# A change to a kernel

A Trainium2 kernel in raw Bass. Each change is traced through the code before it is run; then its result is given, and at the end why.

## The inputs

From the reference program:

~~~python
kernel_name = 'mk_prb_d1_jaxref_r8_c63ea5'
~~~

The reference program's inputs, by name, type and shape:

~~~text
L0_attn_x: float32 [4, 1024, 128]
L0_attn_W_attn: float32 [128, 384]
L0_attn_b_attn: float32 [384]
L0_attn_W_proj: float32 [128, 128]
L0_attn_b_proj: float32 [128]
L0_attn_score_gain: float32 []
L0_ffn_gate_w: float32 [128, 8]
L0_ffn_gate_b: float32 [8]
L0_ffn_w1: float32 [8, 128, 256]
L0_ffn_b1: float32 [8, 256]
L0_ffn_w2: float32 [8, 128, 256]
L0_ffn_b2: float32 [8, 256]
L0_ffn_wg: float32 [8, 256, 256]
L0_ffn_bg: float32 [8, 256]
L0_ffn_w3: float32 [8, 256, 128]
L0_ffn_b3: float32 [8, 128]
~~~

## The kernel

This version passes the check below. Parts that the changes do not touch are left out, as marked.

~~~python
from contextlib import ExitStack
import concourse.bass as bass
from concourse import mybir
F32 = mybir.dt.float32
BF16 = mybir.dt.bfloat16
I32 = mybir.dt.int32
ALU = mybir.AluOpType
ACT = mybir.ActivationFunctionType
AX = mybir.AxisListType.X
P = 128
LN_EPS = 1e-5
SMALL = 1e-6
HUGE = 1e30
HALF = 512
TERMS_Q = (0, 0, 1, 1, 0, 2)
TERMS_K = (0, 1, 0, 1, 2, 0)
VW = 10
SUM_R, SUM_U = 8, 9
def wait(engine, semaphore, value):
    if isinstance(value, int) and value <= 0:
        return
    engine.wait_ge(semaphore, value)
def layer_kernel(nc, x, w_attn, b_attn, w_proj, b_proj, score_gain, gate_w, gate_b,
                 w1, b1, w2, b2, wg, bg, w3, b3, out):
    B, T, C = x.shape
    E, _, F = w1.shape
    H = 16
    D = C // H
    N = B * T
    NT = N // P
    TB = T // P
    assert C == P and D == 8 and F == 2 * P
    TOPK = 2
    NX = -(-(N * TOPK + E * (P - 1)) // P)
    NX += -NX % 4
    NQ = B * H // 4
    CH = T // HALF
    STEPS = [(c, j) for c in range(CH) for j in range(TB) if P * j < HALF * (c + 1)]
    NS = len(STEPS)
    NH = 2 * NS
    LOW = [max(0, P * j - HALF * c) for c, j in STEPS]
    DIAG = [P * j >= HALF * c for c, j in STEPS]
    ND = 2 * sum(DIAG)
    masks_to = lambda y: y // NH * ND + sum(DIAG[z // 2] for z in range(y % NH + 1))
    PIECES, MCOLS = [], TB - 1
# ... lines 46 to 61 left out
    NP = len(PIECES)
    ENDS = [max(k for k in range(NS) if STEPS[k][0] == c) for c in range(CH)]
    LAST = [2 * max(k for k in range(NS) if STEPS[k][0] == c) + 1 for c in range(CH)]
    PLAN = ["V", "VA", "V", "V", "V", "VA", "V", "VA", "V", "A", "V", "", "A", "", "V", "",
            "V", "VA", "V", "VA", "V", "VA", "V", "VA"]
    PIECE_OF = [(h, e) for h in range(NH) for e in PLAN[h]]
    assert len(PIECE_OF) == NP
    R_POOL = {1, 3, 5, 7, 8, 10, 12, 14, 17, 19, 21, 23}
    RLAG, AVLAG = 2, 5
    NU, NW = 8, 8
    NSLOT, NPB = 5, 2
    QUAD_SLOTS = -(-4 * NS // NSLOT) * NSLOT
    slot_of = lambda n: n % (4 * NS) % NSLOT
    def slot_free(n):
        q, k = divmod(n, 4 * NS)
        v = q * QUAD_SLOTS + k - NSLOT
        return v // QUAD_SLOTS * 4 * NS + min(v % QUAD_SLOTS + 1, 4 * NS)
    def pieces_done(m, engine):
        q, k = divmod(m, NP)
        return q * sum(e == engine for _, e in PIECE_OF) + sum(e == engine for _, e in PIECE_OF[:k + 1])
    MID = NQ // 2 - 1
    def by_pool(i, y):
        at = i if y >= 0 or not isinstance(i, int) else i - 1
        if isinstance(at, int) and (at == MID or at == 0 and y % (2 * NH) < 2 * NH - RLAG):
            return False
        return y % NH in R_POOL
    ROUTE_M, ROUTE_PLACES, ROUTE_STEPS = 13, 30, 33
    ctx = ExitStack()
    with ctx:
        def sb(name, shape, dt=F32):
            return ctx.enter_context(nc.sbuf_tensor(name, shape, dt))
        def sem(name):
            return ctx.enter_context(nc.semaphore(name))
        def dram(name, shape, dt=F32):
            return nc.dram_tensor(name, shape, dt, kind="Internal").ap()
# ... lines 97 to 102 left out
        ident = sb("ident", [P, P])
        tri = sb("earlier", [P, P])
        ones = sb("ones", [P, P])
        causal = sb("causal", [P, P])
# ... lines 107 to 110 left out
        wa = sb("wa", [P, 3 * C])
        wgate = sb("wgate", [P, E])
# ... lines 113 to 115 left out
        bv = sb("bv", [1, C])
# ... lines 117 to 120 left out
        xn = sb("xn", [P, NT, C])
        logit = sb("logit", [P, NT, E])
# ... lines 123 to 126 left out
        msum = sb("msum", [P, NQ, 4, MCOLS])
        weights = ExitStack()
        w12, wgs, w3s, b12, bgs, b3s = [weights.enter_context(nc.sbuf_tensor(name, shape, F32)) for name, shape in (
            ("w12", [P, E, 2 * F]), ("wgs", [P, E, 2, F]), ("w3s", [P, E, 2, C]),
            ("b12", [P, E, 2 * F]), ("bgs", [P, E, F]), ("b3s", [P, E, C]))]
        weights.close()
        xr = sb("xr", [P, NT, C])
        gat = sb("gat", [P, 2, NT, C])
        sb("rest_of_weights", [P, E * (7 * F + 3 * C) - 3 * NT * C])
        bank = [ctx.enter_context(nc.psum_tensor(f"bank{i}", [P, 2, HALF], F32)) for i in range(4)]
        c_pool, c_vec = sem("constants_pool"), sem("constants_vec")
        w_in, w_ffn = sem("small_weights_in"), sem("ffn_weights_in")
        x_in, w_late = sem("x_in"), sem("late_weights_in")
        s_gain = sem("gain_sign")
        ln_v, ln_s = sem("ln_vector"), sem("ln_sqrt")
        xnb_ready, tr_done, xnT_ready = sem("xnb_ready"), sem("xn_transposed"), sem("xnT_ready")
        q_mm, k_mm, v_mm, g_mm = sem("q_mm"), sem("k_mm"), sem("v_mm"), sem("gate_mm")
        qk_f = sem("qk_float_ready")
        v_ev, lg_ev, k_mean, m_mm = sem("v_evacuated"), sem("logits_evacuated"), sem("k_mean"), sem("k_mean_mm")
        part_a, part_v = sem("part_rounded"), sem("part_rest")
        part_out, v_out = sem("parts_stored"), sem("v_stored")
        route, r_mm, r_exp = sem("route"), sem("route_mm"), sem("route_exp")
        z_out, xs_out = sem("xs_zeroed"), sem("xs_scattered")
        qk_in = [sem("quad_in0"), sem("quad_in1")]
        s_ready, u_ready, w_done, w_mask = sem("scores_ready"), sem("u_ready"), sem("w_done"), sem("w_masked")
        r_ready = [sem(f"r_ready{i}") for i in range(NW)]
        r_used, u_used = sem("r_used"), sem("u_used")
# ... lines 154 to 161 left out
        fin_in, fin_v, ms_t, rec_out = sem("final_in"), sem("final_vec"), sem("ms_transposed"), sem("rec_stored")
        y_in, yn_ready, proj = [sem("y_in0"), sem("y_in1")], sem("yn_ready"), sem("proj")
        gathered, res_half, res_out = sem("gathered"), sem("result_half"), sem("result_out")
        phase = ExitStack()
        def tmp(name, shape, dt=F32):
            return phase.enter_context(nc.sbuf_tensor(name, shape, dt))
        x_t = tmp("x_t", [P, NT, C])
        st = tmp("st", [P, NT, 6])
        mv = tmp("mv", [P, NT, 2])
        lnw = tmp("lnw", [P, 5, NT])
        xnb = tmp("xnb", [P, TB, C])
        xnT = tmp("xnT", [P, T])
        qkf = tmp("qkf", [P, 2, B, T])
        ksum = tmp("ksum", [P, 2])
        rest = tmp("rest", [P, 2, T])
        parts = tmp("parts", [P, 2, 3, T], BF16)
        vb = tmp("vb", [P, 4, TB, 4, VW])
        rt = [tmp(f"rt{i}", [P, NT, E]) for i in range(6)]
        rs = tmp("rs", [P, 12, NT])
        rx = tmp("rx", [P, NX + 4, E])
# ... lines 182 to 185 left out
        QS = [tmp(f"QS{i}", [P, 2, T], BF16) for i in range(2)]
        KS = [tmp(f"KS{i}", [P, 4, T], BF16) for i in range(2)]
        VS = [tmp(f"VS{i}", [P, TB, 4, VW]) for i in range(2)]
        yq = [tmp(f"yq{i}", [P, CH, HALF]) for i in range(2)]
        junk = [tmp(f"junk{i}", [P, HALF], BF16) for i in range(NPB)]
        OPERANDS = 2 * (T + 2 * T + TB * 4 * VW + T) + NPB * HALF // 2
        U = [tmp(f"U{i}", [P, 2, HALF]) for i in range(NU)]
        W = [tmp(f"W{i}", [P, 2, HALF]) for i in range(NW)]
        phase.close()
        phase.enter_context(nc.sbuf_tensor("operands_of_B", [P, OPERANDS], F32))
        xt = [tmp(f"xt{i}", [P, C]) for i in range(2)]
        xT = [tmp(f"xT{i}", [P, C]) for i in range(2)]
        xb = [tmp(f"xb{i}", [P, 2 * F]) for i in range(2)]
        zb = [tmp(f"zb{i}", [P, F]) for i in range(2)]
        zT = [tmp(f"zT{i}", [P, 2, P]) for i in range(2)]
        gb = [tmp(f"gb{i}", [P, F]) for i in range(2)]
        sg = [tmp(f"sg{i}", [P, F]) for i in range(2)]
# ... lines 203 to 213 left out
        flat = [bk[:, :, :].rearrange("p a n -> p (a n)") for bk in bank]
# ... lines 215 to 217 left out
        def rows_of(ap, n):
            return ap.to_broadcast([P, n])
        score = lambda n: bank[slot_of(n) // 2][:, slot_of(n) % 2, :]
        piece = lambda m: bank[2 + m % NPB][:, 1, :]
        def wait_pieces(engine):
            for e in "VA":
                engine.wait_ge(p_used[e], pieces_done(NP * NQ - 1, e))
        def experts(engine, t):
            at = 4 * (t - 1) if not isinstance(t, int) or t else 0
            return nc.values_load_multi_w_load_instructions(
                te[0:1, at:at + 8] if isinstance(at, int) else te[0:1, bass.ds(at, 8)], engines=[engine],
                min_val=0, max_val=E - 1, skip_runtime_bounds_check_because="te is a minimum with E - 1")[1]
        block = ctx.enter_context(nc.Block())
        @block.sync
        def _(sp):
# ... lines 233 to 250 left out
            def load_quad(q, par):
                for r in range(2):
                    for k in range(len(TERMS_Q)):
                        rows = slice(64 * r + D * k, 64 * r + D * (k + 1))
                        sp.dma_start(QS[par][rows, :, :], qk_q[0, q, r, TERMS_Q[k]]).then_inc(qk_in[par], 16)
                        sp.dma_start(KS[par][rows, r::2, :], qk_q[1, q, r, TERMS_K[k]]).then_inc(qk_in[par], 16)
                sp.dma_start(VS[par][:, :, :, :].rearrange("p t g n -> p t (g n)"), v_d[q]).then_inc(qk_in[par], 16)
            def store_quad(q, i, par):
                sp.wait_ge(acc_ev, (q + 1) * CH)
                for g in range(4):
                    sp.dma_start(acc_q[q, g], yq[par][32 * g:32 * g + VW, :, :].rearrange("p c n -> p (c n)"),
                                 ).then_inc(y_out[par], 16)
            sp.wait_ge(part_out, 16 * 2 * B + 1)
            sp.wait_ge(v_out, 16 * 4 * B + 1)
            sp.wait_ge(route, ROUTE_STEPS)
            sp.wait_ge(c_vec, 8)
# ... lines 267 to 271 left out
                sp.dma_start(wgs[:, e, :, :], wg[e].rearrange("(k p) n -> p k n", p=P)).then_inc(w_ffn, 16)
                sp.dma_start(w3s[:, e, :, :], w3[e].rearrange("(k p) n -> p k n", p=P)).then_inc(w_ffn, 16)
                sp.dma_start(b12[:, e, 0:F], rows_of(b1[e:e + 1], F)).then_inc(w_ffn, 16)
                sp.dma_start(b12[:, e, F:2 * F], rows_of(b2[e:e + 1], F)).then_inc(w_ffn, 16)
                sp.dma_start(bgs[:, e, :], rows_of(bg[e:e + 1], F)).then_inc(w_ffn, 16)
                sp.dma_start(b3s[:, e, :], rows_of(b3[e:e + 1], C)).then_inc(w_ffn, 16)
            with sp.Fori(0, NQ // 2 - 1) as i:
                for par in range(2):
                    store_quad(i * 2 + par, i, par)
                    sp.wait_ge(u_used, (i * 2 + (par + 1)) * NH)
                    load_quad(i * 2 + (par + 2), par)
            sp.wait_ge(xs_out, 16 * 2 * NT)
            sp.wait_ge(u_used, MID * 2 * NH)
            xs_t = xs_d.rearrange("(k p) c -> k p c", p=P)
            def ffn_sp(i, par):
                wait(sp, f["tx"], i - 1)
                sp.dma_start(xt[par][:, :], xs_t[i]).then_inc(fx[par], 16)
            for i in range(2):
                ffn_sp(i, i)
            with sp.Fori(1, NX // 2) as t:
                for par in range(2):
                    ffn_sp(t * 2 + par, par)
            for par in range(2):
                sp.wait_ge(fy[par], 16 * NX // 2)
            sp.dma_start(xr[:, :, :], x_v).then_inc(fin_in, 16)
            for par in range(2):
                store_quad(NQ - 2 + par, NQ // 2 - 1, par)
            for par in range(2):
                sp.wait_ge(y_out[par], 16 * 4 * NQ // 2)
            wait_pieces(sp)
            sp.dma_start(sums[:, 0, :], acc_d[:, SUM_R, :]).then_inc(fin_in, 16)
# ... lines 303 to 320 left out
        def _(pool):
            pool.memset(ident[:, :], 0.0).then_inc(c_pool, 1)
            pool.memset(tri[:, :], 0.0).then_inc(c_pool, 1)
            pool.memset(ones[:, :], 1.0).then_inc(c_pool, 1)
            pool.wait_ge(c_pool, 3)
            pool.affine_select(out=ident[:, :], in_=ident[:, :], compare_op=ALU.not_equal, fill=1.0, base=0,
                               pattern=[[-1, P]], channel_multiplier=1).then_inc(c_pool, 1)
# ... lines 328 to 331 left out
            pool.iota(iota8[:, :], [[1, E]], base=-E, channel_multiplier=0,
                      allow_small_or_imprecise_dtypes=True).then_inc(c_pool, 1)
            pool.iota(iota_t[:, :], [[P, NT]], base=0, channel_multiplier=0,
                      allow_small_or_imprecise_dtypes=True).then_inc(c_pool, 1)
            pool.iota(iota_x[:, :], [[1, NX + 4]], base=-1, channel_multiplier=0,
                      allow_small_or_imprecise_dtypes=True).then_inc(c_pool, 1)
            pool.wait_ge(c_pool, 9)
            with pool.Fori(0, B) as b:
                for n in range(2):
                    for s in range(2):
                        pool.wait_ge(part_a, b * 6 + (2 * n + s + 1))
                        pool.tensor_tensor(gate_p[:, 2 * n + s:2 * n + s + 1], usel[:, 0:1], usel[:, 0:1], ALU.mult)
                        full = rest[:, s, :] if n else qkf[:, s, bass.ds(b, 1), :].rearrange("p a t -> p (a t)")
                        pool.tensor_tensor(rest[:, s, :], full, parts[:, s, n, :], ALU.subtract).then_inc(part_v, 1)
            places = [(k, t) for t in range(NT) for k in range(TOPK)]
            def scatter(x):
                if x == 0:
                    pool.wait_ge(z_out, 16 * 4)
                    pool.wait_ge(route, ROUTE_STEPS)
                for k, t in places[x * len(places) // (2 * NH):(x + 1) * len(places) // (2 * NH)]:
                    pool.indirect_dma_start(xs_d, bass.IndirectOffsetOnAxis(pos[:, k, t:t + 1], 0),
                                            xn[:, t, :], None).then_inc(xs_out, 16)
            def gather(x):
                if x == 0:
                    for par in range(2):
                        pool.wait_ge(fy[par], 16 * NX // 2)
                for k, t in places[x * len(places) // (2 * NH):(x + 1) * len(places) // (2 * NH)]:
                    pool.indirect_dma_start(gat[:, k, t, :], None, ys_d,
                                            bass.IndirectOffsetOnAxis(pos[:, k, t:t + 1], 0)).then_inc(gathered, 16)
            def attention_pool(i, first, drain, move=None):
                for x in range(2 * NH):
                    if move:
                        move(x)
                    if not drain and DIAG[x % NH // 2]:
                        pool.wait_ge(w_done, i * (4 * NH) + 2 * (x + 1))
                        pool.tensor_tensor(W[x % NW][:, :, 0:P], W[x % NW][:, :, 0:P],
                                           causal[:, :].unsqueeze(1).to_broadcast([P, 2, P]),
                                           ALU.mult).then_inc(w_mask, 1)
                    y = x - 1
                    if (y < 0 and first) or (y >= 0 and drain) or not by_pool(i, y):
                        continue
                    w = HALF - LOW[y % NH // 2]
                    if DIAG[y % NH // 2]:
                        pool.wait_ge(w_mask, i * (2 * ND) + masks_to(y))
                    else:
                        pool.wait_ge(w_done, i * (4 * NH) + 2 * (y + 1))
                    pool.tensor_tensor(W[y % NW][:, :, 0:w], W[y % NW][:, :, 0:w], W[y % NW][:, :, 0:w],
                                       ALU.mult).then_inc(r_ready[y % NW], 1)
            attention_pool(0, True, False, scatter)
            with pool.Fori(1, MID) as i:
# ... lines 382 to 386 left out
        def _(act):
            act.dma_start(wa[:, :], w_attn).then_inc(w_in, 16)
            act.dma_start(gain[:, :], rows_of(score_gain, 1)).then_inc(w_in, 16)
            act.dma_start(bq[:, :], b_attn[0:C].rearrange("(p a) -> p a", a=1)).then_inc(w_in, 16)
            act.dma_start(bv[:, :], row(b_attn[2 * C:3 * C])).then_inc(w_in, 16)
            act.dma_start(wgate[:, :], gate_w).then_inc(w_in, 16)
            act.dma_start(bgate[:, :], rows_of(row(gate_b), E)).then_inc(w_late, 16)
            act.dma_start(wp[:, :], w_proj).then_inc(w_late, 16)
            act.dma_start(bp[:, :], rows_of(row(b_proj), C)).then_inc(w_late, 16)
            act.wait_ge(ln_v, 2 * B + 1)
            act.activation(lnw[:, 1, :], lnw[:, 0, :], ACT.Sqrt).then_inc(ln_s, 1)
            act.wait_ge(w_in, 16 * 5)
            act.activation(gsign[:, 0:1], gain[:, :], ACT.Sign).then_inc(s_gain, 1)
            act.activation(gsign[:, 1:2], gain[:, :], ACT.Abs).then_inc(s_gain, 1)
            act.wait_ge(s_gain, 1)
            act.activation(bq_s[:, :], bq[:, :], ACT.Copy, scale=gsign[:, 0:1]).then_inc(s_gain, 1)
            act.wait_ge(s_gain, 3)
            with act.Fori(0, B) as b:
                act.wait_ge(ln_v, b + (2 * B + 8))
                act.copy(xnb[:, :, :], xn[:, bass.ts(b, TB), :]).then_inc(xnb_ready, 1)
                act.wait_ge(tr_done, b + 1)
                act.activation(xnT[:, :], flat[0], ACT.Identity, accum_out=ksum[:, 0:1]).then_inc(xnT_ready, 1)
                act.wait_ge(m_mm, b + 1)
                act.activation(ksum[:, 1:2], bank[0][:, 1, 0:1], ACT.Copy, scale=-1.0 / T).then_inc(k_mean, 1)
                act.wait_ge(k_mm, b + 1)
                act.wait_ge(k_mean, b + 1)
                act.activation(qkf[:, 1, bass.ds(b, 1), :].rearrange("p a t -> p (a t)"), flat[2], ACT.Identity,
                               bias=ksum[:, 1:2]).then_inc(qk_f, 1)
                act.wait_ge(q_mm, b + 1)
                act.activation(qkf[:, 0, bass.ds(b, 1), :].rearrange("p a t -> p (a t)"), flat[1], ACT.Identity,
                               scale=gsign[:, 0:1], bias=bq_s[:, 0:1]).then_inc(qk_f, 1)
                act.wait_ge(g_mm, b + 1)
                act.copy(logit[:, bass.ts(b, TB), :].rearrange("p t e -> p (t e)"),
                         bank[3][:, 1, 0:TB * E]).then_inc(lg_ev, 1)
                act.wait_ge(v_mm, b + 1)
                act.wait_ge(v_out, b * 64 + 1)
                for half, b_v in enumerate((bank[3], bank[0])):
                    for hq in range(4):
                        heads = b_v[:, 0, :].rearrange("p (t q g d) -> p q t g d", q=4, g=4, d=D)[:, hq]
                        last = act.copy(vb[:, hq, half * TB // 2:(half + 1) * TB // 2, :, 0:D], heads)
                last.then_inc(v_ev, 1)
            with act.Fori(0, B) as b:
                act.wait_ge(part_out, b * 32 + 1)
                for n in range(3):
                    for s in range(2):
                        if n:
                            act.wait_ge(part_v, b * 4 + (2 * n - 1 + s))
                        full = rest[:, s, :] if n else qkf[:, s, bass.ds(b, 1), :].rearrange("p a t -> p (a t)")
                        act.copy(parts[:, s, n, :], full).then_inc(part_a, 1)
            act.wait_ge(route, ROUTE_PLACES)
            act.activation(rs[:, 5, :], rs[:, 4, :], ACT.Exp).then_inc(r_exp, 1)
            def attention_act(i, first, drain):
                for x in range(2 * NH):
                    par, h = divmod(x, NH)
                    if not drain:
                        w = HALF - LOW[h // 2]
                        wait(act, u_used, i * (2 * NH) + (x - NU + 1))
                        for r in range(2):
                            act.wait_ge(s_ready, i * (4 * NH) + (2 * x + r + 1))
# ... lines 446 to 472 left out
            def msum_at(q, g, col):
                return msum[:, q, g, col:col + 1] if isinstance(q, int) else msum[:, bass.ds(q, 1), g, col]
# ... lines 475 to 479 left out
            def ffn_act(i, par, lo, hi):
# ... lines 481 to 496 left out
                if lo >= 4 and hi > -4:
                    act.wait_ge(f["ts"], i - 3)
                    wait(act, f["my"], i - 5)
                    act.copy(sT[par][:, :, :].rearrange("p a n -> p (a n)"), bank[2][:, 0, 0:F]).then_inc(f["cs"], 1)
            for i in range(8):
                ffn_act(i, i % 2, i, 1)
# ... lines 503 to 509 left out
            attention_act(MID, True, False)
            attention_act(MID + 1, False, True)
        @block.tensor
        def _(pe):
            pe.wait_ge(c_pool, 9)
            pe.wait_ge(w_in, 16 * 5)
            with pe.Fori(0, B) as b:
                pe.wait_ge(xnb_ready, b + 1)
                for t in range(TB):
                    last = pe.transpose(flat[0][:, t * P:(t + 1) * P], xnb[:, t, :], ident[:, :])
                last.then_inc(tr_done, 1)
                pe.wait_ge(xnT_ready, b + 1)
                pe.matmul(bank[0][:, 1, 0:1], wa[:, C:2 * C], ksum[:, 0:1],
                          start=True, stop=True).then_inc(m_mm, 1)
                for s, done in ((1, k_mm), (0, q_mm)):
                    for c in range(CH):
                        last = pe.matmul(bank[1 + s][:, c, :], wa[:, s * C:(s + 1) * C],
                                         xnT[:, c * HALF:(c + 1) * HALF], start=True, stop=True)
                    last.then_inc(done, 1)
                for t in range(TB):
                    last = pe.matmul(bank[3][:, 1, t * E:(t + 1) * E], xnT[:, t * P:(t + 1) * P], wgate[:, :],
                                     start=True, stop=True)
                last.then_inc(g_mm, 1)
                for t in range(TB):
                    to = bank[0 if t >= TB // 2 else 3][:, 0, t * P % HALF:t * P % HALF + P]
                    pe.matmul(to, xnT[:, t * P:(t + 1) * P], wa[:, 2 * C:3 * C], start=True, stop=False)
                    last = pe.matmul(to, ones[0:1, :], bv[:, :], start=False, stop=True)
                last.then_inc(v_mm, 1)
            pe.wait_ge(v_ev, B)
            pe.wait_ge(route, ROUTE_M)
            m_all = rt[4][:, :, :].rearrange("p t e -> p (t e)")
            pe.matmul(bank[3][:, 0, 0:NT * E], tri[:, :], m_all, start=True, stop=True).then_inc(r_mm, 1)
            pe.matmul(bank[3][:, 1, 0:NT * E], ones[:, :], m_all, start=True, stop=True).then_inc(r_mm, 1)
            def attention_pe(i, first, drain):
                for x in range(2 * NH):
                    par, h = divmod(x, NH)
                    if not drain:
                        c, j = STEPS[h // 2]
                        lo, p = LOW[h // 2], h % 2
                        if h == 0:
                            pe.wait_ge(qk_in[par], (i + 1) * (16 * 25))
                        for r in range(2):
                            wait(pe, w_done, i * (4 * NH) + slot_free(2 * x + r))
                            pe.matmul(score(2 * x + r)[:, 0:HALF - lo], KS[par][:, 2 * p + r, P * j:P * (j + 1)],
                                      QS[par][:, p, HALF * c + lo:HALF * (c + 1)], start=True, stop=True).then_inc(s_ready, 1)
                    for m, (at_h, e) in enumerate(PIECE_OF):
                        if not drain and at_h == h:
                            before = PIECE_OF[m - NPB][1]
                            wait(pe, p_used[before], i * pieces_done(2 * NP - 1, before)
                                 + pieces_done(par * NP + m - NPB, before))
                            at = 0
                            for g, n, k, w, _ in PIECES[m]:
                                last = pe.matmul(piece(m)[:, at:at + w], QS[par][:, g // 2, P * n:P * (n + 1)],
                                                 KS[par][:, g, k:k + w], start=True, stop=True)
                                at += w
                            last.then_inc(p_ready, 1)
                    y, z = x - AVLAG, x - AVLAG - 1
                    has_r = not ((y < 0 and first) or (y >= 0 and drain))
                    has_u = not ((z < 0 and first) or (z >= 0 and drain))
                    if has_r:
                        pe.wait_ge(r_ready[y % NW], i * (2 * NH // NW) + (y // NW + 1))
                    if has_u and z % NH not in LAST:
                        average(z, U[z % NU], True).then_inc(u_used, 1)
                    if has_r:
                        if STEPS[y % NH // 2][1] == 0 and y % 2 == 0:
                            wait(pe, acc_ev, i * (2 * CH) + (y // NH * CH + STEPS[y % NH // 2][0]))
                        average(y, W[y % NW], False).then_inc(r_used, 1)
                        if y % NH in LAST:
                            average(y, U[y % NU], True).then_inc(u_used, 1)
            def average(y, src, of_u):
                c, j = STEPS[y % NH // 2]
                lo = LOW[y % NH // 2]
                for r in range(2):
                    g = y % 2 * 2 + r
                    last = pe.matmul(bank[3][32 * g:32 * g + VW, 0, lo:HALF],
                                     usel[:, :] if of_u else VS[y // NH % 2][:, j, g, :], src[:, r, 0:HALF - lo],
                                     start=(j == 0 and not of_u), stop=(y % NH // 2 in ENDS and of_u),
                                     skip_group_check=True)
                return last
            pe.wait_ge(route, ROUTE_STEPS)
            attention_pe(0, True, False)
            with pe.Fori(1, MID) as i:
                attention_pe(i, False, False)
            attention_pe(MID, False, True)
            for e in "VA":
                pe.wait_ge(p_used[e], MID * pieces_done(2 * NP - 1, e))
            pe.wait_ge(w_done, MID * 4 * NH)
            pe.wait_ge(w_ffn, 16 * 8 * E)
            def ffn_pe(i, t, par, lo, hi, expert):
                o = 1 - par
                if hi > 0:
                    pe.wait_ge(fx[par], (t + 1) * 16)
                    wait(pe, f["cx"], i)
                    pe.transpose(bank[0][:, 0, 0:P], xt[par][:, :], ident[:, :]).then_inc(f["tx"], 1)
                if lo >= 1 and hi > -1:
                    e = expert(1)
# ... lines 606 to 671 left out
        def _(vec):
            vec.memset(usel[:, :], 0.0).then_inc(c_vec, 1)
            vec.memset(msum[:, :, :, :], 0.0).then_inc(c_vec, 1)
            vec.memset(vb[:, :, :, :, :], 0.0).then_inc(c_vec, 1)
            vec.wait_ge(c_vec, 3)
            vec.memset(usel[:, SUM_U:SUM_U + 1], 1.0).then_inc(c_vec, 1)
            vec.memset(vb[:, :, :, :, SUM_R], 1.0).then_inc(v_out, 1)
            vec.memset(gate_v[:, :], 0.0).then_inc(part_out, 1)
            with vec.Fori(0, B) as b:
                tile = lambda t: bass.ds(b * TB + t, 1)
                vec.wait_ge(x_in, b * 16 + 16)
                for t in range(TB):
                    last = vec.bn_stats(st[:, tile(t), :].rearrange("p a c -> p (a c)"),
                                        x_t[:, tile(t), :].rearrange("p a c -> p (a c)"))
                last.then_inc(ln_v, 1)
                vec.wait_ge(ln_v, b * 2 + 1)
                vec.memset(gate_v[:, :], 0.0)
                for t in range(TB):
                    last = vec.bn_aggr(mv[:, tile(t), :].rearrange("p a c -> p (a c)"),
                                       st[:, tile(t), :].rearrange("p a c -> p (a c)"))
                last.then_inc(ln_v, 1)
            vec.wait_ge(ln_v, 2 * B)
            vec.tensor_scalar(lnw[:, 0, :], mv[:, :, 1], LN_EPS, None, ALU.add).then_inc(ln_v, 1)
            vec.wait_ge(ln_s, 1)
            vec.reciprocal(lnw[:, 2, :], lnw[:, 1, :]).then_inc(ln_v, 1)
            vec.wait_ge(ln_v, 2 * B + 2)
            vec.tensor_tensor(lnw[:, 3, :], lnw[:, 0, :], lnw[:, 2, :], ALU.mult).then_inc(ln_v, 1)
            vec.wait_ge(ln_v, 2 * B + 3)
            vec.tensor_tensor(lnw[:, 4, :], lnw[:, 3, :], lnw[:, 1, :], ALU.add).then_inc(ln_v, 1)
# ... lines 701 to 715 left out
            def chain(*instructions):
                steps[0] += 1
                instructions[-1].then_inc(route, 1)
                vec.wait_ge(route, steps[0])
# ... lines 720 to 767 left out
                  vec.tensor_scalar(te[:, :], rxs[:, :], float(E - 1), None, ALU.min))
            chain(*[vec.tensor_tensor(to, rt[3][:, :, :], chosen[:, :, :], ALU.mult)
                    for to, chosen in ((rt[0][:, :, :], rt[2]), (rt[1][:, :, :], rt[5]))])
            chain(*[vec.tensor_reduce(rs[:, 7 + k, :], rt[k][:, :, :], AX, ALU.add) for k in range(TOPK)])
            chain(vec.tensor_copy(pos[:, :, :], rs[:, 7:9, :]))
            assert steps[0] == ROUTE_PLACES, steps
            vec.wait_ge(r_exp, 1)
            chain(vec.tensor_scalar(rs[:, 6, :], rs[:, 5, :], 1.0, None, ALU.add))
            chain(vec.reciprocal(prob[:, :, 0], rs[:, 6, :]))
            chain(vec.tensor_tensor(prob[:, :, 1], rs[:, 5, :], prob[:, :, 0], ALU.mult))
            assert steps[0] == ROUTE_STEPS, steps
            def attention_vec(i):
                for x in range(2 * NH):
                    par, h = divmod(x, NH)
                    for m, (at_h, e) in enumerate(PIECE_OF):
                        if at_h == h and e == "V":
                            q = i * 2 + par
                            vec.wait_ge(p_ready, q * NP + (m + 1))
                            at = 0
                            for g, n, k, w, col in PIECES[m]:
                                to = msum[:, q, g, col:col + 1] if isinstance(q, int) else msum[:, bass.ds(q, 1), g, col]
                                last = vec.tensor_scalar(junk[m % NPB][:, at:at + w], piece(m)[:, at:at + w], 0.0, None,
                                                         ALU.max, ALU.add, accum_out=to)
                                at += w
                            last.then_inc(p_used["V"], 1)
                    w = HALF - LOW[h // 2]
                    wait(vec, r_used, i * (2 * NH) + (x - NW + 1))
                    for r in range(2):
                        vec.wait_ge(u_ready, i * (4 * NH) + (2 * x + r + 1))
                        vec.scalar_tensor_tensor(W[x % NW][:, r, 0:w], score(2 * x + r)[:, 0:w], 0.0,
                                                 U[x % NU][:, r, 0:w], ALU.max, ALU.mult).then_inc(w_done, 1)
            vec.wait_ge(part_out, 16 * 2 * B + 1)
            vec.wait_ge(v_out, 16 * 4 * B + 1)
            for par in range(2):
                vec.memset(QS[par][:, :, :], 0.0).then_inc(c_vec, 1)
                vec.memset(KS[par][:, :, :], 0.0).then_inc(c_vec, 1)
            attention_vec(0)
            with vec.Fori(1, MID) as i:
                attention_vec(i)
            vec.wait_ge(w_ffn, 16 * 8 * E)
            def ffn_vec(i, t, par, lo, hi, expert):
                o = 1 - par
                if lo >= 1 and hi > -1:
                    e = expert(1)
                    vec.wait_ge(f["mx"], i)
                    vec.tensor_tensor(xb[o][:, :], bank[0][:, 1, :], b12[:, bass.ds(e, 1), :].rearrange("p a n -> p (a n)"),
                                      ALU.add).then_inc(f["bx"], 1)
                    vec.wait_ge(f["bx"], i)
                    wait(vec, f["tz"], i - 2)
                    vec.tensor_tensor(zb[o][:, :], xb[o][:, 0:F], xb[o][:, F:2 * F], ALU.mult).then_inc(f["z"], 1)
                if lo >= 3 and hi > -3:
                    e = expert(3)
                    vec.wait_ge(f["mg"], i - 2)
                    wait(vec, f["sl"], i - 4)
                    vec.tensor_tensor(gb[o][:, :], bank[1][:, 1, 0:F], bgs[:, bass.ds(e, 1), :].rearrange("p a n -> p (a n)"),
                                      ALU.add).then_inc(f["bg"], 1)
                if lo >= 5:
                    e = expert(5)
                    vec.wait_ge(f["my"], i - 4)
                    wait(vec, fy[o], (t + (par - 7) // 2 + 1) * 16)
                    vec.tensor_tensor(yb[o][:, :], bank[2][:, 1, 0:C], b3s[:, bass.ds(e, 1), :].rearrange("p a n -> p (a n)"),
                                      ALU.add).then_inc(f["by"], 1)
# ... lines 830 to 835 left out
                    ffn_vec(t * 4 + k, t * 2 + k // 2, k % 2, 9, 1, lambda back: es[k - back + 5])
            es = experts(mybir.EngineType.DVE, NX // 4)
            for i in range(NX, NX + 5):
                ffn_vec(i, i // 2, i % 2, 9, NX - i, lambda back: es[min(i - NX - back + 5, 7)])
            for par in range(2):
                vec.wait_ge(fy[par], 16 * NX // 2)
            attention_vec(MID)
            vec.wait_ge(s_gain, 2)
            vec.reciprocal(gsign[:, 2:3], gsign[:, 1:2]).then_inc(s_gain, 1)
            wait_pieces(vec)
            by_n = msum[:, :, :, :].rearrange("p q g n -> p n (q g)")
            cut = MCOLS - (TB - 1)
            vec.memset(mrow[:, TB - 1, :], 0.0)
# ... lines 849 to 852 left out
            n64 = B * H
            vec.tensor_tensor(fw[:, 1, :], sums[:, 1, :], flat[3][0:n64, :], ALU.add).then_inc(fin_v, 1)
            vec.wait_ge(fin_v, 1)
            vec.tensor_scalar(fw[:, 2, :], fw[:, 1, :], 2.0 / T, SMALL, ALU.mult, ALU.add).then_inc(fin_v, 1)
            vec.wait_ge(fin_v, 2)
            vec.wait_ge(s_gain, 4)
            vec.tensor_scalar(fw[:, 1, :], fw[:, 2, :], gsign[0:n64, 2:3], None, ALU.mult).then_inc(fin_v, 1)
            vec.wait_ge(fin_v, 3)
            vec.tensor_tensor(fw[:, 2, :], fw[:, 1, :], fw[:, 1, :], ALU.mult).then_inc(fin_v, 1)
# ... lines 862 to 884 left out
_INS = ["L0_attn_x", "L0_attn_W_attn", "L0_attn_b_attn", "L0_attn_W_proj", "L0_attn_b_proj", "L0_attn_score_gain",
        "L0_ffn_gate_w", "L0_ffn_gate_b", "L0_ffn_w1", "L0_ffn_b1", "L0_ffn_w2", "L0_ffn_b2", "L0_ffn_wg",
        "L0_ffn_bg", "L0_ffn_w3", "L0_ffn_b3"]
def kernel(**inputs):
# ... lines 889 to 893 left out
    for name in _INS:
# ... lines 895 to 898 left out
        args.append(nc.dram_tensor("in_" + name, a.shape, mybir.dt.from_np(a.dtype), kind="ExternalInput").ap())
    shape = np.asarray(inputs["L0_attn_x"]).shape
    args.append(nc.dram_tensor("out", shape, F32, kind="ExternalOutput").ap())
# ... lines 902 to 905 left out
~~~

## The check

Each version is built for the chip and then run in the instruction-level simulator with its race detector on. The run must end, and the outputs must be finite and agree with the reference within bounds. A version can fail by a data race, a semaphore race, a deadlock, NaN or inf, wrong values, a read of memory that it has not written, or a refusal by the build. The simulator fills memory that was never written with NaN and refuses most reads of bytes that still belong to an earlier tile.

## Change 1, to the kernel above

~~~diff
--- before.py
+++ after.py
@@ -130,9 +130,15 @@
             ("w12", [P, E, 2 * F]), ("wgs", [P, E, 2, F]), ("w3s", [P, E, 2, C]),
             ("b12", [P, E, 2 * F]), ("bgs", [P, E, F]), ("b3s", [P, E, C]))]
         weights.close()
+        x_t, xnT_all = [weights.enter_context(nc.sbuf_tensor(name, shape, F32)) for name, shape in (
+            ("x_t", [P, NT, C]), ("xnT_all", [P, B, T]))]
+        xnb = [weights.enter_context(nc.sbuf_tensor(f"xnb{i}", [P, TB, C], F32)) for i in range(2)]
+        xnT = [weights.enter_context(nc.sbuf_tensor(f"xnT{i}", [P, T], F32)) for i in range(2)]
+        weights.close()
         xr = sb("xr", [P, NT, C])
         gat = sb("gat", [P, 2, NT, C])
         sb("rest_of_weights", [P, E * (7 * F + 3 * C) - 3 * NT * C])
+        xt = [sb(f"xt{i}", [P, C]) for i in range(2)]
         bank = [ctx.enter_context(nc.psum_tensor(f"bank{i}", [P, 2, HALF], F32)) for i in range(4)]
         c_pool, c_vec = sem("constants_pool"), sem("constants_vec")
         w_in, w_ffn = sem("small_weights_in"), sem("ffn_weights_in")
@@ -140,6 +146,7 @@
         s_gain = sem("gain_sign")
         ln_v, ln_s = sem("ln_vector"), sem("ln_sqrt")
         xnb_ready, tr_done, xnT_ready = sem("xnb_ready"), sem("xn_transposed"), sem("xnT_ready")
+        xnT_kept = sem("xnT_kept")
         q_mm, k_mm, v_mm, g_mm = sem("q_mm"), sem("k_mm"), sem("v_mm"), sem("gate_mm")
         qk_f = sem("qk_float_ready")
         v_ev, lg_ev, k_mean, m_mm = sem("v_evacuated"), sem("logits_evacuated"), sem("k_mean"), sem("k_mean_mm")
@@ -165,14 +172,12 @@
         phase = ExitStack()
         def tmp(name, shape, dt=F32):
             return phase.enter_context(nc.sbuf_tensor(name, shape, dt))
-        x_t = tmp("x_t", [P, NT, C])
         st = tmp("st", [P, NT, 6])
         mv = tmp("mv", [P, NT, 2])
         lnw = tmp("lnw", [P, 5, NT])
-        xnb = tmp("xnb", [P, TB, C])
-        xnT = tmp("xnT", [P, T])
         qkf = tmp("qkf", [P, 2, B, T])
-        ksum = tmp("ksum", [P, 2])
+        ksum = tmp("ksum", [P, B])
+        k_off = tmp("k_off", [P, 1])
         rest = tmp("rest", [P, 2, T])
         parts = tmp("parts", [P, 2, 3, T], BF16)
         vb = tmp("vb", [P, 4, TB, 4, VW])
@@ -193,7 +198,6 @@
         W = [tmp(f"W{i}", [P, 2, HALF]) for i in range(NW)]
         phase.close()
         phase.enter_context(nc.sbuf_tensor("operands_of_B", [P, OPERANDS], F32))
-        xt = [tmp(f"xt{i}", [P, C]) for i in range(2)]
         xT = [tmp(f"xT{i}", [P, C]) for i in range(2)]
         xb = [tmp(f"xb{i}", [P, 2 * F]) for i in range(2)]
         zb = [tmp(f"zb{i}", [P, F]) for i in range(2)]
@@ -275,22 +279,26 @@
                 sp.dma_start(b12[:, e, F:2 * F], rows_of(b2[e:e + 1], F)).then_inc(w_ffn, 16)
                 sp.dma_start(bgs[:, e, :], rows_of(bg[e:e + 1], F)).then_inc(w_ffn, 16)
                 sp.dma_start(b3s[:, e, :], rows_of(b3[e:e + 1], C)).then_inc(w_ffn, 16)
-            with sp.Fori(0, NQ // 2 - 1) as i:
+            def next_quad(i, par):
+                store_quad(i * 2 + par, i, par)
+                sp.wait_ge(u_used, i * (2 * NH) + (par + 1) * NH)
+                load_quad(i * 2 + (par + 2), par)
+            with sp.Fori(0, MID - 1) as i:
                 for par in range(2):
-                    store_quad(i * 2 + par, i, par)
-                    sp.wait_ge(u_used, (i * 2 + (par + 1)) * NH)
-                    load_quad(i * 2 + (par + 2), par)
+                    next_quad(i, par)
+            next_quad(MID - 1, 0)
             sp.wait_ge(xs_out, 16 * 2 * NT)
-            sp.wait_ge(u_used, MID * 2 * NH)
             xs_t = xs_d.rearrange("(k p) c -> k p c", p=P)
             def ffn_sp(i, par):
                 wait(sp, f["tx"], i - 1)
                 sp.dma_start(xt[par][:, :], xs_t[i]).then_inc(fx[par], 16)
             for i in range(2):
                 ffn_sp(i, i)
+            store_quad(2 * MID - 1, MID - 1, 1)
             with sp.Fori(1, NX // 2) as t:
                 for par in range(2):
                     ffn_sp(t * 2 + par, par)
+            load_quad(NQ - 1, 1)
             for par in range(2):
                 sp.wait_ge(fy[par], 16 * NX // 2)
             sp.dma_start(xr[:, :, :], x_v).then_inc(fin_in, 16)
@@ -336,7 +344,7 @@
             pool.iota(iota_x[:, :], [[1, NX + 4]], base=-1, channel_multiplier=0,
                       allow_small_or_imprecise_dtypes=True).then_inc(c_pool, 1)
             pool.wait_ge(c_pool, 9)
-            with pool.Fori(0, B) as b:
+            with pool.Fori(0, B // 2) as b:
                 for n in range(2):
                     for s in range(2):
                         pool.wait_ge(part_a, b * 6 + (2 * n + s + 1))
@@ -362,7 +370,7 @@
                 for x in range(2 * NH):
                     if move:
                         move(x)
-                    if not drain and DIAG[x % NH // 2]:
+                    if not drain and not move and DIAG[x % NH // 2]:
                         pool.wait_ge(w_done, i * (4 * NH) + 2 * (x + 1))
                         pool.tensor_tensor(W[x % NW][:, :, 0:P], W[x % NW][:, :, 0:P],
                                            causal[:, :].unsqueeze(1).to_broadcast([P, 2, P]),
@@ -401,30 +409,40 @@
             act.wait_ge(s_gain, 1)
             act.activation(bq_s[:, :], bq[:, :], ACT.Copy, scale=gsign[:, 0:1]).then_inc(s_gain, 1)
             act.wait_ge(s_gain, 3)
+            with act.Fori(0, B // 2) as i:
+                for par in range(2):
+                    act.wait_ge(ln_v, i * 2 + (2 * B + 8 + par))
+                    act.copy(xnb[par][:, :, :], xn[:, bass.ds(i * 2 * TB + par * TB, TB), :]).then_inc(xnb_ready, 1)
+                for par in range(2):
+                    act.wait_ge(tr_done, i * 2 + par + 1)
+                    act.activation(xnT[par][:, :], flat[par], ACT.Identity,
+                                   accum_out=ksum[:, bass.ds(i * 2 + par, 1)]).then_inc(xnT_ready, 1)
+                for par in range(2):
+                    act.wait_ge(g_mm, i * 2 + par + 1)
+                    act.copy(logit[:, bass.ds(i * 2 * TB + par * TB, TB), :].rearrange("p t e -> p (t e)"),
+                             bank[par][:, 0, 0:TB * E]).then_inc(lg_ev, 1)
+                for par in range(2):
+                    act.wait_ge(xnT_ready, i * 2 + par + 1)
+                    act.copy(xnT_all[:, bass.ds(i * 2 + par, 1), :].rearrange("p a t -> p (a t)"),
+                             xnT[par][:, :]).then_inc(xnT_kept, 1)
+                for par in range(2):
+                    act.wait_ge(v_mm, i * 2 + par + 1)
+                    act.wait_ge(v_out, i * 128 + par * 64 + 1)
+                    for hq in range(4):
+                        heads = flat[2 + par].rearrange("p (t q g d) -> p q t g d", q=4, g=4, d=D)[:, hq]
+                        last = act.copy(vb[:, hq, :, :, 0:D], heads)
+                    last.then_inc(v_ev, 1)
             with act.Fori(0, B) as b:
-                act.wait_ge(ln_v, b + (2 * B + 8))
-                act.copy(xnb[:, :, :], xn[:, bass.ts(b, TB), :]).then_inc(xnb_ready, 1)
-                act.wait_ge(tr_done, b + 1)
-                act.activation(xnT[:, :], flat[0], ACT.Identity, accum_out=ksum[:, 0:1]).then_inc(xnT_ready, 1)
                 act.wait_ge(m_mm, b + 1)
-                act.activation(ksum[:, 1:2], bank[0][:, 1, 0:1], ACT.Copy, scale=-1.0 / T).then_inc(k_mean, 1)
+                act.activation(k_off[:, :], bank[2][:, 0, 0:1], ACT.Copy, scale=-1.0 / T).then_inc(k_mean, 1)
                 act.wait_ge(k_mm, b + 1)
                 act.wait_ge(k_mean, b + 1)
-                act.activation(qkf[:, 1, bass.ds(b, 1), :].rearrange("p a t -> p (a t)"), flat[2], ACT.Identity,
-                               bias=ksum[:, 1:2]).then_inc(qk_f, 1)
+                act.activation(qkf[:, 1, bass.ds(b, 1), :].rearrange("p a t -> p (a t)"), flat[0], ACT.Identity,
+                               bias=k_off[:, 0:1]).then_inc(qk_f, 1)
                 act.wait_ge(q_mm, b + 1)
                 act.activation(qkf[:, 0, bass.ds(b, 1), :].rearrange("p a t -> p (a t)"), flat[1], ACT.Identity,
                                scale=gsign[:, 0:1], bias=bq_s[:, 0:1]).then_inc(qk_f, 1)
-                act.wait_ge(g_mm, b + 1)
-                act.copy(logit[:, bass.ts(b, TB), :].rearrange("p t e -> p (t e)"),
-                         bank[3][:, 1, 0:TB * E]).then_inc(lg_ev, 1)
-                act.wait_ge(v_mm, b + 1)
-                act.wait_ge(v_out, b * 64 + 1)
-                for half, b_v in enumerate((bank[3], bank[0])):
-                    for hq in range(4):
-                        heads = b_v[:, 0, :].rearrange("p (t q g d) -> p q t g d", q=4, g=4, d=D)[:, hq]
-                        last = act.copy(vb[:, hq, half * TB // 2:(half + 1) * TB // 2, :, 0:D], heads)
-                last.then_inc(v_ev, 1)
+            act.wait_ge(qk_f, 2 * B + 2)
             with act.Fori(0, B) as b:
                 act.wait_ge(part_out, b * 32 + 1)
                 for n in range(3):
@@ -513,33 +531,41 @@
         def _(pe):
             pe.wait_ge(c_pool, 9)
             pe.wait_ge(w_in, 16 * 5)
-            with pe.Fori(0, B) as b:
-                pe.wait_ge(xnb_ready, b + 1)
-                for t in range(TB):
-                    last = pe.transpose(flat[0][:, t * P:(t + 1) * P], xnb[:, t, :], ident[:, :])
-                last.then_inc(tr_done, 1)
-                pe.wait_ge(xnT_ready, b + 1)
-                pe.matmul(bank[0][:, 1, 0:1], wa[:, C:2 * C], ksum[:, 0:1],
-                          start=True, stop=True).then_inc(m_mm, 1)
-                for s, done in ((1, k_mm), (0, q_mm)):
-                    for c in range(CH):
-                        last = pe.matmul(bank[1 + s][:, c, :], wa[:, s * C:(s + 1) * C],
-                                         xnT[:, c * HALF:(c + 1) * HALF], start=True, stop=True)
-                    last.then_inc(done, 1)
-                for t in range(TB):
-                    last = pe.matmul(bank[3][:, 1, t * E:(t + 1) * E], xnT[:, t * P:(t + 1) * P], wgate[:, :],
-                                     start=True, stop=True)
-                last.then_inc(g_mm, 1)
-                for t in range(TB):
-                    to = bank[0 if t >= TB // 2 else 3][:, 0, t * P % HALF:t * P % HALF + P]
-                    pe.matmul(to, xnT[:, t * P:(t + 1) * P], wa[:, 2 * C:3 * C], start=True, stop=False)
-                    last = pe.matmul(to, ones[0:1, :], bv[:, :], start=False, stop=True)
-                last.then_inc(v_mm, 1)
+            with pe.Fori(0, B // 2) as i:
+                for par in range(2):
+                    pe.wait_ge(xnb_ready, i * 2 + par + 1)
+                    for t in range(TB):
+                        last = pe.transpose(flat[par][:, t * P:(t + 1) * P], xnb[par][:, t, :], ident[:, :])
+                    last.then_inc(tr_done, 1)
+                for par in range(2):
+                    pe.wait_ge(xnT_ready, i * 2 + par + 1)
+                    for t in range(TB):
+                        last = pe.matmul(bank[par][:, 0, t * E:(t + 1) * E], xnT[par][:, t * P:(t + 1) * P], wgate[:, :],
+                                         start=True, stop=True)
+                    last.then_inc(g_mm, 1)
+                for par in range(2):
+                    for t in range(TB):
+                        to = flat[2 + par][:, t * P:(t + 1) * P]
+                        pe.matmul(to, xnT[par][:, t * P:(t + 1) * P], wa[:, 2 * C:3 * C], start=True, stop=False)
+                        last = pe.matmul(to, ones[0:1, :], bv[:, :], start=False, stop=True)
+                    last.then_inc(v_mm, 1)
             pe.wait_ge(v_ev, B)
             pe.wait_ge(route, ROUTE_M)
             m_all = rt[4][:, :, :].rearrange("p t e -> p (t e)")
             pe.matmul(bank[3][:, 0, 0:NT * E], tri[:, :], m_all, start=True, stop=True).then_inc(r_mm, 1)
             pe.matmul(bank[3][:, 1, 0:NT * E], ones[:, :], m_all, start=True, stop=True).then_inc(r_mm, 1)
+            with pe.Fori(0, B) as b:
+                pe.wait_ge(xnT_kept, b + 1)
+                for s, done in ((1, k_mm), (0, q_mm)):
+                    pe.wait_ge(qk_f, b * 2 + 2 - s)
+                    if s == 1:
+                        pe.matmul(bank[2][:, 0, 0:1], wa[:, C:2 * C], ksum[:, bass.ds(b, 1)],
+                                  start=True, stop=True).then_inc(m_mm, 1)
+                    for c in range(CH):
+                        last = pe.matmul(bank[1 - s][:, c, :], wa[:, s * C:(s + 1) * C],
+                                         xnT_all[:, bass.ds(b, 1), c * HALF:(c + 1) * HALF].rearrange("p a t -> p (a t)"),
+                                         start=True, stop=True)
+                    last.then_inc(done, 1)
             def attention_pe(i, first, drain):
                 for x in range(2 * NH):
                     par, h = divmod(x, NH)
@@ -587,6 +613,7 @@
                                      skip_group_check=True)
                 return last
             pe.wait_ge(route, ROUTE_STEPS)
+            pe.wait_ge(qk_f, 2 * B + 2)
             attention_pe(0, True, False)
             with pe.Fori(1, MID) as i:
                 attention_pe(i, False, False)
@@ -677,6 +704,7 @@
             vec.memset(usel[:, SUM_U:SUM_U + 1], 1.0).then_inc(c_vec, 1)
             vec.memset(vb[:, :, :, :, SUM_R], 1.0).then_inc(v_out, 1)
             vec.memset(gate_v[:, :], 0.0).then_inc(part_out, 1)
+            vec.memset(rest[:, 0, 0:1], 0.0).then_inc(qk_f, 2)
             with vec.Fori(0, B) as b:
                 tile = lambda t: bass.ds(b * TB + t, 1)
                 vec.wait_ge(x_in, b * 16 + 16)
@@ -771,12 +799,23 @@
             chain(*[vec.tensor_reduce(rs[:, 7 + k, :], rt[k][:, :, :], AX, ALU.add) for k in range(TOPK)])
             chain(vec.tensor_copy(pos[:, :, :], rs[:, 7:9, :]))
             assert steps[0] == ROUTE_PLACES, steps
+            with vec.Fori(B // 2, B) as b:
+                for n in range(2):
+                    for s in range(2):
+                        vec.wait_ge(part_a, b * 6 + (2 * n + s + 1))
+                        full = rest[:, s, :] if n else qkf[:, s, bass.ds(b, 1), :].rearrange("p a t -> p (a t)")
+                        vec.tensor_tensor(rest[:, s, :], full, parts[:, s, n, :], ALU.subtract).then_inc(part_v, 1)
             vec.wait_ge(r_exp, 1)
             chain(vec.tensor_scalar(rs[:, 6, :], rs[:, 5, :], 1.0, None, ALU.add))
             chain(vec.reciprocal(prob[:, :, 0], rs[:, 6, :]))
             chain(vec.tensor_tensor(prob[:, :, 1], rs[:, 5, :], prob[:, :, 0], ALU.mult))
             assert steps[0] == ROUTE_STEPS, steps
-            def attention_vec(i):
+            def attention_vec(i, masks=False):
+                def mask(x):
+                    if masks and x >= 0 and DIAG[x % NH // 2]:
+                        vec.wait_ge(w_done, i * (4 * NH) + 2 * (x + 1))
+                        vec.tensor_tensor(W[x % NW][:, :, 0:P], W[x % NW][:, :, 0:P],
+                                          causal[:, :].unsqueeze(1).to_broadcast([P, 2, P]), ALU.mult).then_inc(w_mask, 1)
                 for x in range(2 * NH):
                     par, h = divmod(x, NH)
                     for m, (at_h, e) in enumerate(PIECE_OF):
@@ -796,12 +835,14 @@
                         vec.wait_ge(u_ready, i * (4 * NH) + (2 * x + r + 1))
                         vec.scalar_tensor_tensor(W[x % NW][:, r, 0:w], score(2 * x + r)[:, 0:w], 0.0,
                                                  U[x % NU][:, r, 0:w], ALU.max, ALU.mult).then_inc(w_done, 1)
+                    mask(x - 1)
+                mask(2 * NH - 1)
             vec.wait_ge(part_out, 16 * 2 * B + 1)
             vec.wait_ge(v_out, 16 * 4 * B + 1)
             for par in range(2):
                 vec.memset(QS[par][:, :, :], 0.0).then_inc(c_vec, 1)
                 vec.memset(KS[par][:, :, :], 0.0).then_inc(c_vec, 1)
-            attention_vec(0)
+            attention_vec(0, True)
             with vec.Fori(1, MID) as i:
                 attention_vec(i)
             vec.wait_ge(w_ffn, 16 * 8 * E)
@@ -839,7 +880,7 @@
                 ffn_vec(i, i // 2, i % 2, 9, NX - i, lambda back: es[min(i - NX - back + 5, 7)])
             for par in range(2):
                 vec.wait_ge(fy[par], 16 * NX // 2)
-            attention_vec(MID)
+            attention_vec(MID, True)
             vec.wait_ge(s_gain, 2)
             vec.reciprocal(gsign[:, 2:3], gsign[:, 1:2]).then_inc(s_gain, 1)
             wait_pieces(vec)
~~~

### Trace

1. The diff in order.
 - Memory: `x_t`, new `xnT_all`, and two-deep `xnb` and `xnT` move into the weights region. `xt` becomes a permanent `sb`, semaphore `xnT_kept` is added, `ksum` is [P,B], and `k_off` is new.
 - SP: the quad loop runs to MID-1. The `u_used` wait before the FFN loads is gone, and `load_quad(NQ - 1, 1)` moves after them.
 - Pool: splits only b < B//2, and makes no masks when `move` is set.
 - ACT and PE: the prelude becomes a pair loop (transpose, gate, v) plus a later q/k loop. `qk_f` paces it, and PE waits for 2B+2 before attention.
 - Vector: memset with `qk_f` += 2, splits for b ≥ B//2, and masks in passes 0 and MID.

2. Sizes. The 24 entries of PLAN give NH=24, NS=12, so T=1024, TB=8, CH=2. B=4 and E=8 are taken as a working case, which gives NT=32, NQ=16, MID=7. The weights hold 8·(1792+384)=17408 floats. The new tenants take 4096+4096+2048+2048=12288 floats, so they stay inside. `xt` adds 1 KiB; the whole total cannot be formed, and the growth is small. The prelude part of `phase` shrinks.

3. Do the weight loads overwrite live `xnT_all`? SP first waits `part_out` 16·2·B+1. Those stores follow every ACT part copy, which follow `act.wait_ge(qk_f, 2 * B + 2)`, hence every q and k matmul. `x_t`, `xnb` and `xnT` are consumed earlier in the same chain. Lines 267 to 271 are hidden but come after these waits.

4. ACT/PE pair loop, i=0. ACT fills `xnb[0]` and `xnb[1]`; PE transposes into flat[0] and flat[1]; ACT evacuates each to `xnT[par]`. PE writes gates to `bank[par][:, 0, 0:64]` only after `xnT_ready` par+1, so the flat[par] read is over. v goes to flat[2] and flat[3].
 At i=1, may PE transpose over unread gates in bank[0]? It waits `xnb_ready` 3, and ACT issues that copy after the logit copies. The Trainium skill describes ScalarE's queue as strict FIFO, so this increment follows them. v in flat[2] likewise waits `xnT_ready` 4, issued after the vb copies. ACT rewrites `xnT[par]` only after `v_mm` 2, and `xnb` only after `tr_done` 2. All four reuses are covered.

5. The single `vb`: ACT waits `v_out` i·128+par·64+1, which is b·64+1 for b=2i+par. `v_ev` rises once per b, in the par loop. The view of flat, 8·4·4·8=1024, has destination [P,8,4,8]. Shapes match. Each v group finishes its start/stop pair before the next `start=True` in that bank, so the cleared bits harm no open sum.

6. q/k loop. Where does `qk_f` stand? The memset adds 2. At b=0, PE waits 1 (s=1) and 2 (s=0); both are met by that one increment, because ACT's first increment needs `k_mm`. ACT makes it 3 (k) and 4 (q). At b=1, s=1 waits 3: flat[0] is read, and so is bank[2], since the `k_off` evacuation precedes k in ACT. s=0 waits 4 for flat[1]. At b=3 the waits are 7 and 8, and the final value is 10=2B+2. k uses bank[0] and q uses bank[1], matching ACT's flat[0] and flat[1].
 Initial users of banks 0 to 3 are closed by `pe.wait_ge(v_ev, B)`. `r_mm` keeps bank[3] alone.
 An increment of 2 by a compute engine: the Trainium skill gives 1 for compute semaphores; the DMA value is 16. Nothing printed shows a refusal of 2. It is a residual risk, as is the rearrange of a half row with a size-1 `a` dimension.

7. Writers of new names. `ksum[:, b]` comes from accum_out of the xnT evacuation; ACT waits `xnT_ready` itself before the `xnT_all` copy, and PE waits `xnT_kept` b+1. `k_off` is read after `k_mean`. The accumulator column is [P,1], in SBUF. Each operand is written first.

8. Can two engines' `part_v` increments mix? Pool gives 1 to 8 for b=0,1. Vector's first waits `part_a` 13, and ACT reached 12 only after waiting `part_v` 8. So they are ordered. `rest` at b=2 is rewritten after ACT's twelfth copy. For n=1, Vector waits `part_a` 15, which follows ACT's wait on `part_v` 9, so its own write of `rest` is complete. The early memset of `rest` precedes everything through PE's `qk_f` wait.
 Deadlock? ACT stalls at b=2 until Vector reaches ROUTE_PLACES. Vector needs `lg_ev` and `r_mm`, both issued before the q/k loop. `r_exp` is waited after the splits. No cycle appears.

9. Masks. ND=16, so 32 per pass. Vector in pass 0 issues mask(x-1) after W(x), and mask(47) at the end: 32 increments. Pool at i=1 waits w_mask 32+masks_to(-1)=32+0 for y=-1, but its own mask at x=0 first raises the count, after `w_done` 98. Does that let 32 be met without Vector's mask(47)? No: `w_done` 98 comes after mask(47) in Vector's FIFO.
 Middle x=9: mask(8) needs `w_done` 18, both halves just issued. ACT's R waits are hidden; with RLAG=2 in view, mask(x-2) is issued at Vector step x-1, before U(x) is needed.
 At MID, Vector's masks follow the FFN, whose `mx` comes from PE after the drain waited the remaining `r_ready`, so Pool's last mask has counted. Pool's MID calls lie in hidden lines; the balance needs the gather pass to carry `move`, which is what `gather` exists for.

10. SP. The loop covers i=0..5, loading quads 2..13; `next_quad(6, 0)` stores 12 and loads 14. Store 13 comes after two `xt` loads, and load 15 comes last. Is quad 15 loaded over operands PE still reads for quad 13, with the `u_used` wait gone? `ffn_sp(2, 0)` waits `f["tx"]` ≥ 1, later ones more, and PE issues those transposes after `attention_pe(MID, False, True)`. TensorE matmuls complete in program order, so the reads are done.
 Early `xt` writes are safe because `xt` no longer overlays U/W. `qk_in[1]` reaches 8·400 for PE's wait at i=7. The store of quad 13 waits `acc_ev` 28, reachable without the FFN. `yq` is inside OPERANDS, so FFN tiles spare it.

11. Pool in pass 0 now issues scatters without pacing by `w_done`; `z_out` and `route` still gate them, and SP waits `xs_out` for all of them. QS and KS memsets by Vector follow `part_out` and `v_out`, so no prelude tile beneath is live.

12. Weighing: no fault was reached on printed lines. The riskiest new access is the load of quad 15 without `u_used`, closed by `wait(sp, f["tx"], i - 1)`; next are the mask handover to Vector and the `qk_f` increment of 2. The hidden Pool and ACT lines leave some doubt. The forecast is that the version passes.

Verdict before the run: it passes the check (chance of passing: 77 in 100).

### Result

The version passed the check.

## Why change 1 passed

A near version deadlocked:

~~~text
DeadlockException: Deadlock detected!
simulate(): machine quiescent with 9 timeline(s) still parked — deadlock:
  Core 0: DVE waits for ACT, ACT waits for DVE.
  The program has branches, so an instruction said to be still to come may never run.
  Core 0: DVE is stuck at I-6840 (TensorScalarPtr, kernel.py:803): route_exp (Sem128) is 0 and must be >= 1. ACT I-1590 (Activation, kernel.py:455) would add 1, but comes 10 instructions after I-1574, where ACT is stuck.
[cut]
~~~

From that version to this one:

~~~diff
--- before.py
+++ after.py
@@ -800,9 +800,4 @@
             chain(vec.tensor_copy(pos[:, :, :], rs[:, 7:9, :]))
             assert steps[0] == ROUTE_PLACES, steps
-            vec.wait_ge(r_exp, 1)
-            chain(vec.tensor_scalar(rs[:, 6, :], rs[:, 5, :], 1.0, None, ALU.add))
-            chain(vec.reciprocal(prob[:, :, 0], rs[:, 6, :]))
-            chain(vec.tensor_tensor(prob[:, :, 1], rs[:, 5, :], prob[:, :, 0], ALU.mult))
-            assert steps[0] == ROUTE_STEPS, steps
             with vec.Fori(B // 2, B) as b:
                 for n in range(2):
@@ -811,4 +806,9 @@
                         full = rest[:, s, :] if n else qkf[:, s, bass.ds(b, 1), :].rearrange("p a t -> p (a t)")
                         vec.tensor_tensor(rest[:, s, :], full, parts[:, s, n, :], ALU.subtract).then_inc(part_v, 1)
+            vec.wait_ge(r_exp, 1)
+            chain(vec.tensor_scalar(rs[:, 6, :], rs[:, 5, :], 1.0, None, ALU.add))
+            chain(vec.reciprocal(prob[:, :, 0], rs[:, 6, :]))
+            chain(vec.tensor_tensor(prob[:, :, 1], rs[:, 5, :], prob[:, :, 0], ALU.mult))
+            assert steps[0] == ROUTE_STEPS, steps
             def attention_vec(i, masks=False):
                 def mask(x):
~~~

The easiest place to break is the split of the q/k remainders, which Pool now makes only for b below `B // 2` and Vector for the rest. With B=4 (a working value), Pool raises `part_v` to 8. ACT at b=2 makes two part copies (`part_a` 14), then waits for `part_v` 9, which only Vector's new loop can give. ACT issues `act.activation(rs[:, 5, :], rs[:, 4, :], ACT.Exp).then_inc(r_exp, 1)` only after its whole parts loop. So Vector must finish its splits before it waits for `r_exp`.

The passing version places `with vec.Fori(B // 2, B) as b:` before `vec.wait_ge(r_exp, 1)`. `ROUTE_PLACES` is already reached there, so ACT's later wait on `route` is met too.

The near version had `vec.wait_ge(r_exp, 1)` and the three chains first. Its message shows DVE stuck with `route_exp` at 0, while ACT's increment comes 10 instructions after the place where ACT is stuck. ACT's own wait is cut from the message; it is likely the one on `part_v`. The rule comes from the code and the message: each engine's stream runs in order, so a wait placed before the work that its producer needs closes a cycle.

On a chip. No chip run of this version is shown, and a pass in the simulator leaves that open.

The trace in hindsight. Step 8 decided it: it saw ACT stall at b=2 and closed the cycle with "`r_exp` is waited after the splits".

Step 9's middle trip is false: "mask(8) needs `w_done` 18, both halves just issued". Step index 4 is (c=1, j=0), and 0 ≥ 512 fails, so `DIAG[4]` is false and mask(8) issues no wait and no multiply. The masked x in a pass are 0 to 7 and 16 to 23, then 24 to 31 and 40 to 47: 32 in all, so the step's total stands.

The pass settles, for the simulator, the `qk_f` increment of 2 and the size-1 rearrange. The balance of masks in pass MID rested on left-out Pool lines, and step 3 on left-out part stores; the passing run bears both out.

To carry over. When part of a producer's loop moves to another engine, check that the new producer issues it before any wait on something the consumer signals only after consuming that loop's results.
